# A change to a kernel

A Trainium2 kernel in raw Bass. Each change is traced through the code before it is run; then its result is given, and at the end why.

## The inputs

The reference program's inputs, by name, type and shape:

~~~text
x: float32 [64, 128, 128]
adj: float32 [128, 128]
L0_gnn_Wg0: float32 [128, 128]
L0_gnn_bg0: float32 [128]
L0_gnn_Wg1: float32 [128, 128]
L0_gnn_bg1: float32 [128]
L0_gnn_Wih: float32 [4, 512, 128]
L0_gnn_Whh: float32 [4, 512, 128]
L0_gnn_bih: float32 [4, 512]
L0_gnn_bhh: float32 [4, 512]
L1_gnn_W1: float32 [128, 128]
L1_gnn_b1: float32 [128]
L1_gnn_W2: float32 [128, 128]
L1_gnn_b2: float32 [128]
L2_gnn_W: float32 [3, 128, 128]
L2_gnn_bias: float32 [128]
L3_gnn_Wqkv: float32 [128, 384]
L3_gnn_Wo: float32 [128, 128]
~~~

## The kernel

This version passes the check below. Parts that the changes do not touch are left out, as marked.

~~~python
from contextlib import ExitStack
import concourse.bass as bass
from concourse import mybir
F32 = mybir.dt.float32
ALU = mybir.AluOpType
ACT = mybir.ActivationFunctionType
AX = mybir.AxisListType
N = 128
GB = 4
GW = GB * N
SKIPS = 4
PTS = 16
SWEEPS = 2
RQI = 2
LN_EPS = 1e-5
NEG = -1e30
TINY = 1e-30
GUARD = 1e-20
EPS_LAPACK = 2.0 ** -24
def build(nc, x, adj, Wg0, bg0, Wg1, bg1, Wih, Whh, bih, bhh, W1, b1, W2, b2, W3, b3, Wqkv, Wo, out):
    B = x.shape[0]
    G = B // GB
    T = B * N
    with ExitStack() as ctx:
        sbuf = lambda name, shape: ctx.enter_context(nc.sbuf_tensor(name, shape, F32))
        sem = lambda name: ctx.enter_context(nc.semaphore(name))
        bank = [ctx.enter_context(nc.psum_tensor(f"bank{i}", [128, 512], F32)) for i in range(8)]
        ident, ones, below, sub = (sbuf(n, [N, N]) for n in
            ("ident", "ones", "below", "sub"))
        iota_f = sbuf("iota_f", [N, N])
        iota_p = sbuf("iota_p", [N, 1])
        half = sbuf("half", [N, GB])
        nhalf = sbuf("nhalf", [N, GB])
        adj_sb, adjT = sbuf("adj_sb", [N, N]), sbuf("adjT", [N, N])
        adj3T = sbuf("adj3T", [N, 3 * N])
        mask = sbuf("mask", [N, N])
        AQ = sbuf("AQ", [N, 2 * N])
        lap, deg_row = sbuf("lap", [N, N]), sbuf("deg_row", [N, N])
        colw = sbuf("colw", [N, 3])
        masks = sbuf("masks", [N, N, 2])
        hs = sbuf("hs", [N, 24])
        D_rep, E_rep, NE2 = sbuf("D_rep", [N, N]), sbuf("E_rep", [N, N]), sbuf("NE2", [N, N])
        shifts = sbuf("shifts", [N, PTS])
        steps_f = sbuf("steps_f", [N, PTS])
        pivots = sbuf("pivots", [N, N, PTS])
        recip = sbuf("recip", [N, 2, PTS])
        cnt = sbuf("cnt", [N, PTS])
        cmpb = sbuf("cmpb", [N, N, PTS])
        QFB = sbuf("QFB", [N, 2, N])
        RFB = sbuf("RFB", [N, 2, N])
        gam, onehot, dxs = sbuf("gam", [N, N]), sbuf("onehot", [N, N]), sbuf("dxs", [N, N])
        zdn, zup, zt = sbuf("zdn", [N, N]), sbuf("zup", [N, N]), sbuf("zt", [N, N])
        es = sbuf("es", [N, 64])
        VT, U, UT = sbuf("VT", [N, N]), sbuf("U", [N, N]), sbuf("UT", [N, N])
# ... lines 55 to 61 left out
        NPG = 4 * SKIPS
# ... lines 63 to 75 left out
        NA = ("agg", "lin", "lin1", "mix")
# ... lines 77 to 79 left out
        cmp_read = sem("cmp_read")
        waited = sem("waited")
        aggA = [cell[:, (3 * L + 0) * GW:(3 * L + 1) * GW] for L in range(2)]
        linA = [cell[:, (3 * L + 1) * GW:(3 * L + 2) * GW].rearrange("p (b n) -> p b n", n=N) for L in range(2)]
        lin1A = [cell[:, (3 * L + 2) * GW:(3 * L + 3) * GW].rearrange("p (b n) -> p b n", n=N) for L in range(2)]
        def slots(t, n):
            return [t[:, i * GW:(i + 1) * GW].rearrange("p (b n) -> p b n", n=N) for i in range(n)]
# ... lines 87 to 98 left out
        NB = ("back", "agg", "lin", "lout", "spec", "split0", "split1", "split2", "mixs", "xT", "qk", "val", "score",
# ... lines 100 to 103 left out
        LN = [{n: sem(f"ln{i}_{n}") for n in ("in", "stat", "aggr", "ve", "rstd", "out")} for i in range(4)]
        out_stored = [sem("out_stored0"), sem("out_stored1")]
        FUNC = {0: ACT.Sigmoid, 1: ACT.Sigmoid, 2: ACT.Tanh, 3: ACT.Sigmoid}
        ORDER = {3: (0, 2, 3), 4: (0, 2, 1, 3)}
# ... lines 108 to 110 left out
        def halves(eng, body):
            body(0, True, False, 1)
            body(2, True, True, 2)
            with eng.Fori(4, G - 1, 2) as g:
                body(g, True, True, 0)
            body(G, False, True, 0)
        def windows(p, g, s):
            v4 = hid[:, :].rearrange("p (b t) -> p b t", t=N)[:, :, 0:N // p * p]
            v4 = v4.rearrange("p b (w q) -> p b w q", q=p)
            return v4[:, bass.ds(g * PER[p], PER[p]), :, s]
        def cells(t, p, g, lane):
            W = PER[p] * (N // p)
            return t[:, lane * W:(lane + 1) * W] if p == 1 else t[:, bass.ds(g * W, W)]
        def pairs(eng, n, body):
            body(0, True)
            with eng.Fori(2, n - 1, 2) as g:
                body(g, False)
        PER = {1: GB, 2: 2 * GB, 3: 2 * GB, 4: 4 * GB}
        stages, units, ngates = [], 0, 0
        for p in range(1, SKIPS + 1):
            for s in range(p):
                ng = 3 if s == 0 else 4
                stages.append((p, s, PER[p], N // p, ng, units, ngates))
                units += B // PER[p]
                ngates += ng * (B // PER[p])
        UNITS, NGATES = units, ngates
        const_ready = sem("const_ready")
        e_vec, e_ten, e_pool = sem("e_vec"), sem("e_ten"), sem("e_pool")
        S = {n: sem(n) for n in ("hh_step", "sums_done", "norm_done", "pcol_done", "prep_done", "vp_done", "vrep_done")}
        step_sems = range(S["hh_step"].num, S["vrep_done"].num + 1)
        assert len(step_sems) == len(S)
        S.update({n: sem(n) for n in ("col_ready", "ns_ready", "v_ready", "vp_in", "qrep_done", "q_upd")})
        NSTEP, UNROLL = N - 2, 7
        assert NSTEP % UNROLL == 0
        eig_done = sem("eig_done")
        stored = sem("stored")
        S_rq = {n: sem("rq_" + n) for n in ("n2", "rn")}
        rq_chain, sw_chain = sem("rq_chain"), sem("sw_chain")
        cmp_ready, cmp_summed = sem("cmp_ready"), sem("cmp_summed")
        lam_in, lam_out, vec_signed, vt_ready = sem("lam_in"), sem("lam_out"), sem("vec_signed"), sem("vt_ready")
        RQ_STEPS = 3 * (N - 1) + 24
        block = ctx.enter_context(nc.Block())
        x_g = x.rearrange("b t d -> t b d")
        out_g = out.rearrange("b t d -> t b d")
        @block.sync
        def _(sp):
            sp.dma_start(adj_sb[:, :], adj).then_inc(ld_adj, 16)
            sp.dma_start(wnat[:, 0:NPG, :], Wih.rearrange("p (g u) i -> u (p g) i", g=4)).then_inc(ld_lstm, 16)
            sp.dma_start(wnat[:, NPG:2 * NPG, :], Whh.rearrange("p (g u) i -> u (p g) i", g=4)).then_inc(ld_lstm, 16)
            sp.dma_start(b_nat[:, 0, :], bih.rearrange("p (g u) -> (p g) u", g=4)).then_inc(ld_lstm, 16)
            sp.dma_start(b_nat[:, 1, :], bhh.rearrange("p (g u) -> (p g) u", g=4)).then_inc(ld_lstm, 16)
            for dst, src in ((Wg0_sb, Wg0), (Wg1_sb, Wg1), (W1_sb, W1), (W2_sb, W2), (Wo_sb, Wo)):
                sp.dma_start(dst[:, :], src).then_inc(ld_w, 16)
            sp.dma_start(W3_sb[:, :, :], W3.rearrange("k f o -> f k o")).then_inc(ld_w, 16)
            sp.dma_start(Wqkv_sb[:, :, :], Wqkv.rearrange("c (k d) -> c k d", k=3)).then_inc(ld_w, 16)
            sp.dma_start(bg0_row[:, :], bg0.unsqueeze(0)).then_inc(ld_w, 16)
            sp.dma_start(bg1_row[:, :], bg1.unsqueeze(0)).then_inc(ld_w, 16)
            sp.dma_start(b1_col[:, :], b1.unsqueeze(1)).then_inc(ld_w, 16)
            sp.dma_start(b2_rep[:, :], b2.unsqueeze(0).broadcast_to([N, N])).then_inc(ld_w, 16)
            sp.dma_start(b3_rep[:, :], b3.unsqueeze(0).broadcast_to([N, N])).then_inc(ld_w, 16)
            def load_first(g, first):
                for L in range(2):
                    if not first:
                        sp.wait_ge(pA["agg"], g + L - 1)
                    sp.dma_start(xs[L][:, :, :], x_g[:, bass.ds((g + L) * GB, GB), :]).then_inc(ld_x[L], 16)
            pairs(sp, G, load_first)
            def load_again(g, first):
                for L in range(2):
                    if first:
                        sp.wait_ge(pA["agg"], G)
                    else:
                        sp.wait_ge(LN[0]["in"], g + L - 1)
                    sp.dma_start(xs[L][:, :, :], x_g[:, bass.ds((g + L) * GB, GB), :]).then_inc(ld_x[L], 16)
            pairs(sp, G, load_again)
        @block.scalar
        def _(act):
            for i in range(8):
                dst = (WihT if i < 4 else WhhT)[:, 4 * (i % 4):4 * (i % 4) + 4, :]
                act.wait_ge(wt_done, i + 1)
                act.activation(dst, bank[4 + i % 4][:, :].rearrange("p (m j) -> p m j", j=N), ACT.Copy)\
                    .then_inc(wt_read, 1)
            act.wait_ge(setup_done, 1)
            act.activation(WqkvT[:, :, :], bank[4][:, 0:3 * N].rearrange("p (m j) -> p m j", j=N), ACT.Copy)\
                .then_inc(setup_read, 1)
            act.wait_ge(setup_done, 2)
            act.activation(b_col[:, :], bank[5][:, 0:NPG], ACT.Copy).then_inc(setup_read, 1)
            act.wait_ge(setup_done, 3)
            act.activation(rows_row[:, :, :], bank[6][0:1, 0:N].unsqueeze(1).broadcast_to([1, GB, N]), ACT.Copy)\
                .then_inc(setup_read, 1)
            act.wait_ge(setup_done, 4)
            act.activation(Wqk[:, :], bank[7][:, 0:N], ACT.Copy).then_inc(setup_read, 1)
            act.activation(Wvo[:, :], bank[7][:, N:2 * N], ACT.Copy).then_inc(setup_read, 1)
            def first_layer(g, first):
                for name, k, func in (("agg", 0, ACT.Copy), ("lin", 1, ACT.Relu), ("lin1", 0, ACT.Copy), ("mix", 1, ACT.Relu)):
                    for L in range(2):
                        src = bank[4 + 2 * L + k][:, :]
                        dst = {"agg": aggA[L], "lin": linA[L], "lin1": lin1A[L],
                               "mix": hid[:, bass.ds((g + L) * GW, GW)]}[name]
                        if name.startswith("lin"):
                            src = src.rearrange("p (b n) -> p b n", n=N)
                        act.wait_ge(pA[name], g + L + 1)
                        act.activation(dst, src, func).then_inc(rA[name], 1)
            pairs(act, G, first_layer)
            for p, s, nb, nw, ng, u0, n0 in stages:
                n = B // nb
                def tanh(g, lane):
                    act.wait_ge(c_done, u0 + g + 1)
                    act.activation(tanhc[lane][:, 0:nb * nw], cells(cell, p, g, lane), ACT.Tanh).then_inc(tanh_done, 1)
                def unit(g, first):
                    for lane in range(2):
                        if not (first and u0 == 0):
                            act.wait_ge(h_done, u0 + g + lane - 1)
                        for k, gate in enumerate(ORDER[ng]):
                            act.wait_ge(gate_done, n0 + (g + lane) * ng + k + 1)
                            act.activation(gates[lane][:, k, 0:nb * nw], bank[4 * lane + k][:, 0:nb * nw], FUNC[gate],
                                           bias=b_col[:, 4 * (p - 1) + gate:4 * (p - 1) + gate + 1])\
                                .then_inc(gate_read, 1)
                        if not (first and lane == 0):
                            tanh(g + lane - 1, 1 - lane)
                pairs(act, n, unit)
                tanh(n - 1, 1)
            def later(g, spectral, attention, first):
                def evac(half, name, dst, k, func=ACT.Copy, **kw):
                    if not (spectral if half == 1 else attention):
                        return
                    for L in range(2):
                        src = byg((bank1 if half == 1 else bank2)(L, k))
                        act.wait_ge(pB[name], g + L + 1 - 2 * (half - 1))
                        act.activation(dst[L], src, func, **kw).then_inc(rB[name], 1)
                evac(2, "split0", Y0, 0)
                evac(2, "split1", Y1, 1)
# ... lines 242 to 247 left out
                if attention:
                    for L in range(2):
                        act.wait_ge(sm_max, g + L - 1)
                        for b in range(GB):
                            ins = act.activation(SC[L][:, b, :], SC[L][:, b, :], ACT.Exp, bias=smax[L][:, b:b + 1],
# ... lines 253 to 255 left out
                if attention:
                    for L in range(2):
                        act.wait_ge(LN[3]["out"], g + L - 1)
                        act.dma_start(out_g[:, bass.ds((g + L - 2) * GB, GB), :], OUTB[L]).then_inc(out_stored[L], 16)
            halves(act, later)
            for L in range(2):
                act.wait_ge(out_stored[L], 16 * (G // 2))
        @block.gpsimd
        def _(pool):
            for t in (ident, sub, below, ones):
                pool.memset(t[:, :], 0.0 if t in (ident, sub) else 1.0).then_inc(e_pool, 1)
            pool.memset(masks[:, :, :], 1.0).then_inc(e_pool, 1)
            pool.memset(half[:, :], 0.5).then_inc(e_pool, 1)
            pool.memset(nhalf[:, :], -0.5).then_inc(e_pool, 1)
# ... lines 270 to 274 left out
                      allow_small_or_imprecise_dtypes=True).then_inc(const_ready, 1)
            pool.wait_ge(e_pool, 7)
            pool.affine_select(out=ident[:, :], in_=ident[:, :], compare_op=ALU.not_equal, fill=1.0, base=0,
                               pattern=[[-1, N]], channel_multiplier=1).then_inc(const_ready, 1)
            pool.affine_select(out=sub[:, :], in_=sub[:, :], compare_op=ALU.not_equal, fill=1.0, base=-1,
                               pattern=[[-1, N]], channel_multiplier=1).then_inc(const_ready, 1)
            pool.affine_select(out=below[:, :], in_=below[:, :], compare_op=ALU.is_gt, fill=0.0, base=0,
                               pattern=[[-1, N]], channel_multiplier=1).then_inc(const_ready, 1)
            pool.affine_select(out=masks[:, :, :], in_=masks[:, :, :], compare_op=ALU.is_gt, fill=0.0, base=-1,
                               pattern=[[-1, N], [1, 2]], channel_multiplier=1).then_inc(const_ready, 1)
            pool.wait_ge(e_vec, 6)
            pool.tensor_tensor(hs[:, 4:5], hs[:, 3:4], nhalf[:, 0:1], ALU.pow).then_inc(e_pool, 1)
            with pool.Fori(0, NSTEP - UNROLL + 1, UNROLL) as k0:
                for i in range(UNROLL):
                    pool.wait_ge(S["ns_ready"], k0 + i + 1)
                    pool.tensor_tensor(hs[:, 9:10], hs[:, 8:9], half[:, 0:1], ALU.pow).then_inc(S["norm_done"], 1)
            pool.wait_ge(e_vec, 3)
            pool.tensor_tensor(adj3T[:, 0:N], adjT[:, :], ident[:, :], ALU.mult).then_inc(e_pool, 1)
            pool.tensor_tensor(adj3T[:, N:2 * N], adjT[:, :], below[:, :], ALU.mult).then_inc(e_pool, 1)
            pool.wait_ge(e_pool, 10)
            pool.tensor_tensor(adj3T[:, 2 * N:3 * N], adjT[:, :], adj3T[:, 0:N], ALU.subtract).then_inc(e_pool, 1)
            pool.wait_ge(e_pool, 11)
            pool.tensor_tensor(adj3T[:, 2 * N:3 * N], adj3T[:, 2 * N:3 * N], adj3T[:, N:2 * N], ALU.subtract)\
                .then_inc(e_pool, 1)
            pool.affine_select(out=mask[:, :], in_=adj_sb[:, :], compare_op=ALU.is_ge, fill=NEG, base=0,
                               pattern=[[-1, N]], channel_multiplier=1).then_inc(e_pool, 1)
            muls = 0
            for p, s, nb, nw, ng, u0, n0 in stages:
                n, W = B // nb, nb * nw
                def hidden(g, lane):
                    pool.wait_ge(tanh_done, u0 + g + 1)
                    o, tc = gates[lane][:, ng - 1, 0:W], tanhc[lane][:, 0:W]
                    if s < p - 1:
                        dst = cells(hprev, p, g, lane)
                    else:
                        dst = windows(p, g, s)
                        o, tc = (a.rearrange("p (b w) -> p b w", w=nw) for a in (o, tc))
                    pool.sem_inc(waited, 1)
                    pool.tensor_tensor(dst, o, tc, ALU.mult).then_inc(h_done, 1)
                def unit(g, first):
                    for lane in range(2):
                        c = cells(cell, p, g + lane, lane)
                        gi, gg, gf = (gates[lane][:, k, 0:W] for k in range(3))
                        pool.wait_ge(gate_read, n0 + (g + lane) * ng + 2)
                        pool.sem_inc(waited, 1)
                        if s == 0:
                            pool.tensor_tensor(c, gi, gg, ALU.mult).then_inc(c_done, 1)
                        else:
                            m = muls + 2 * (g + lane)
                            pool.tensor_tensor(gi, gi, gg, ALU.mult).then_inc(c_mul, 1)
                            pool.wait_ge(gate_read, n0 + (g + lane) * ng + 3)
                            pool.sem_inc(waited, 1)
                            pool.tensor_tensor(c, gf, c, ALU.mult).then_inc(c_mul, 1)
                            pool.wait_ge(c_mul, m + 2)
                            pool.sem_inc(waited, 1)
                            pool.tensor_tensor(c, c, gi, ALU.add).then_inc(c_done, 1)
                        if not (first and lane == 0):
# ... lines 332 to 338 left out
            def later(g, spectral, attention, first):
                def root(i, val):
                    for L in range(2):
                        pool.wait_ge(LN[i]["ve"], val + L)
                        pool.tensor_tensor(rstd[i][L][:, :], ve[i][L][:, :], nhalf[:, 0:GB], ALU.pow)\
                            .then_inc(LN[i]["rstd"], 1)
                if spectral:
                    for L in range(2):
                        if first != 1:
                            pool.wait_ge(pB["back"], g + L - 1)
                            pool.sem_inc(waited, 1)
                        pool.tensor_copy(HS[L], hid[:, bass.ds((g + L) * GW, GW)].rearrange("p (b n) -> p b n", n=N))\
                            .then_inc(hid_copied, 1)
# ... lines 352 to 361 left out
                    root(3, g - 1)
            halves(pool, later)
        @block.tensor
        def _(pe):
            pe.wait_ge(const_ready, 7)
            pe.wait_ge(ld_adj, 16)
            pe.transpose(bank[0][:, 0:N], adj_sb[:, :], ident[:, :]).then_inc(e_ten, 1)
            pe.wait_ge(e_vec, 8)
            pe.matmul(bank[1][:, 0:N], ones[:, :], deg_row[:, :], start=True, stop=True).then_inc(e_ten, 1)
            pe.wait_ge(e_vec, 12)
            pe.transpose(bank[0][:, 0:N], lap[:, :], ident[:, :]).then_inc(e_ten, 1)
            pe.wait_ge(e_vec, 15)
            vcol = hs[:, 12:13]
            vwide = bass.AP(tensor=vcol.tensor, offset=vcol.offset, ap=[list(vcol.ap[0]), [0, N]]) if False else vcol.broadcast_to([N, N])
            xwide = colw[:, 1:2].broadcast_to([N, N])
            pe.wait_ge(S["q_upd"], 1)
            pe.matmul(bank[7][:, 0:N], vwide, AQ[:, N:2 * N], start=True, stop=True).then_inc(S["qrep_done"], 1)
            with pe.Fori(0, NSTEP - UNROLL + 1, UNROLL) as k0:
                for i in range(UNROLL):
                    t = k0 + i + 1
                    pe.wait_ge(S["col_ready"], t)
                    pe.matmul(bank[2][:, 0:3], xwide, colw[:, :], start=True, stop=True).then_inc(S["sums_done"], 1)
                    pe.wait_ge(S["v_ready"], t)
                    pe.matmul(bank[3][:, 0:1], AQ[:, 0:N], vcol, start=True, stop=True).then_inc(S["pcol_done"], 1)
                    pe.matmul(bank[5][:, 0:N], vwide, AQ[:, 0:N], start=True, stop=True).then_inc(S["prep_done"], 1)
                    pe.wait_ge(S["vp_in"], t)
                    pe.matmul(bank[6][:, 0:1], ones[:, :], hs[:, 16:17], start=True, stop=True).then_inc(S["vp_done"], 1)
                    pe.transpose(bank[4][:, 0:N], vwide, ident[:, :]).then_inc(S["vrep_done"], 1)
                    pe.wait_ge(S["q_upd"], t + 1)
                    pe.matmul(bank[7][:, 0:N], vwide, AQ[:, N:2 * N], start=True, stop=True).then_inc(S["qrep_done"], 1)
            pe.wait_ge(e_vec, 17)
            pe.matmul(bank[0][:, 0:N], ones[:, :], gam[:, :], start=True, stop=True)
            pe.matmul(bank[0][:, N:2 * N], ones[:, :], dxs[:, :], start=True, stop=True).then_inc(e_ten, 1)
            pe.wait_ge(ld_lstm, 64)
            for i in range(8):
                if i >= 4:
                    pe.wait_ge(wt_read, i - 3)
                for m in range(4):
                    mm = pe.transpose(bank[4 + i % 4][:, m * N:(m + 1) * N], wnat[:, 4 * i + m, :], ident[:, :])
                mm.then_inc(wt_done, 1)
            pe.wait_ge(ld_w, 16 * 12)
            pe.wait_ge(wt_read, 5)
# ... lines 404 to 407 left out
            pe.matmul(bank[5][:, 0:NPG], b_nat[:, 0, :], ident[0:NPG, 0:NPG], start=True, stop=False)
            pe.matmul(bank[5][:, 0:NPG], b_nat[:, 1, :], ident[0:NPG, 0:NPG], start=False, stop=True).then_inc(setup_done, 1)
            pe.wait_ge(wt_read, 7)
            pe.matmul(bank[6][0:1, 0:N], ones[:, 0:1], adjT[:, :], start=True, stop=True).then_inc(setup_done, 1)
            pe.wait_ge(wt_read, 8)
            pe.wait_ge(setup_read, 1)
# ... lines 414 to 416 left out
            def first_layer(g, first):
# ... lines 418 to 423 left out
                for L in range(2):
# ... lines 425 to 427 left out
                    pe.matmul(bk(L, 1)[:, :], bg0_row[:, :], rows_row[:, :, :].rearrange("p b n -> p (b n)"), start=True, stop=False)
                    pe.matmul(bk(L, 1)[:, :], Wg0_sb[:, :], aggA[L], start=False, stop=True).then_inc(pA["lin"], 1)
                for L in range(2):
                    pe.wait_ge(rA["lin"], g + L + 1)
# ... lines 432 to 449 left out
            for q, (p, s, nb, nw, ng, u0, n0) in enumerate(stages):
                n, W = B // nb, nb * nw
                fewer = min(ng, stages[q - 1][4]) if q else ng
                def unit(g, first):
                    for lane in range(2):
# ... lines 455 to 467 left out
                        if s > 0:
                            pe.wait_ge(h_done, u0 - n + u + 1)
                            for k, gate in enumerate(ORDER[ng]):
                                pe.matmul(out_k[k], WhhT[:, 4 * (p - 1) + gate, :], cells(hprev, p, u, lane),
                                          start=False, stop=True).then_inc(gate_done, 1)
                pairs(pe, n, unit)
                h_base[p] = u0
            pe.wait_ge(gate_read, NGATES)
            pe.wait_ge(lam_in, 1)
            pe.matmul(bank[2][:, 0:1], ones[:, :], es[:, 20:21], start=True, stop=True).then_inc(lam_out, 1)
            pe.wait_ge(vec_signed, 1)
            pe.transpose(bank[3][:, 0:N], zt[:, :], ident[:, :]).then_inc(e_ten, 1)
            pe.wait_ge(vt_ready, 1)
            pe.matmul(bank[4][:, 0:N], AQ[:, N:2 * N], VT[:, :], start=True, stop=True)
            pe.matmul(bank[5][:, 0:N], VT[:, :], AQ[:, N:2 * N], start=True, stop=True).then_inc(e_ten, 1)
            pe.wait_ge(eig_done, 1)
            pe.wait_ge(e_pool, 13)
            flat = lambda a: a.rearrange("p b n -> p (b n)")
            def later(g, spectral, attention, first):
                one = lambda L: g + L + 1
                two = lambda L: g + L - 1
                def each(half, name, k, lhsT, rhs, waits):
                    if not (spectral if half == 1 else attention):
                        return
                    for L in range(2):
                        for s in waits:
                            pe.wait_ge(s, (one if half == 1 else two)(L))
                        bk = (bank1 if half == 1 else bank2)(L, k)
                        for b in range(GB):
# ... lines 497 to 502 left out
                def whole(half, name, k, lhsT, src, waits):
                    if not (spectral if half == 1 else attention):
                        return
                    for L in range(2):
                        for s in waits:
                            pe.wait_ge(s, (one if half == 1 else two)(L))
                        bk = (bank1 if half == 1 else bank2)(L, k)
                        pe.matmul(bk[:, :], lhsT, flat(src[L]), start=True, stop=True).then_inc(pB[name], 1)
# ... lines 511 to 536 left out
        def _(v):
            n = [0]
            def step(ins):
                n[0] += 1
                ins.then_inc(e_vec, 1)
                v.wait_ge(e_vec, n[0])
# ... lines 543 to 550 left out
            step(v.scalar_tensor_tensor(hs[:, 5:6], hs[:, 0:1], hs[:, 1:2], hs[:, 2:3], ALU.add, ALU.subtract))
            step(v.tensor_scalar(hs[:, 3:4], hs[:, 5:6], TINY, None, ALU.max))
            v.wait_ge(e_pool, 8)
            step(v.scalar_tensor_tensor(hs[:, 6:7], hs[:, 5:6], 0.0, hs[:, 4:5], ALU.is_gt, ALU.mult))
            step(v.tensor_scalar(deg_row[:, :], ident[:, :], hs[:, 6:7], None, ALU.mult))
            step(v.scalar_tensor_tensor(lap[:, :], ident[:, :], hs[:, 5:6], adj_sb[:, :], ALU.mult, ALU.subtract))
            step(v.tensor_scalar(lap[:, :], lap[:, :], hs[:, 6:7], None, ALU.mult))
            v.wait_ge(e_ten, 2)
            step(v.tensor_tensor(lap[:, :], lap[:, :], bank[1][:, 0:N], ALU.mult))
            step(v.tensor_copy(AQ[:, N:2 * N], ident[:, :]))
            v.wait_ge(e_ten, 3)
            step(v.tensor_tensor(AQ[:, 0:N], lap[:, :], bank[0][:, 0:N], ALU.add))
            step(v.tensor_scalar(AQ[:, 0:N], AQ[:, 0:N], 0.5, None, ALU.mult))
            A, QT = AQ[:, 0:N], AQ[:, N:2 * N]
            tail, norm2, alpha = (bank[2][:, i:i + 1] for i in range(3))
            x, vc = colw[:, 1:2], hs[:, 12:13]
            ns4, norm, sgn, negflag, subsgn, abs_a, nsmin, den, ntau, u1, u1t, w0, u2, vp_in = (
                hs[:, i:i + 1] for i in (8, 9, 10, 11, 15, 17, 14, 18, 19, 20, 21, 22, 23, 16))
            def update_q(k):
                v.wait_ge(S["qrep_done"], k + 1)
                return v.scalar_tensor_tensor(QT, bank[7][:, 0:N], u1, QT, ALU.mult, ALU.add).then_inc(S["q_upd"], 1)
            def householder(k, i, c):
                def own(ins):
                    nonlocal c
                    c += 1
                    ins.then_inc(S["hh_step"], 1)
                    return c
                v.tensor_tensor(colw[:, 0:2], masks[:, bass.ds(k, 1), :].rearrange("p a b -> p (a b)"),
                                AQ[:, bass.ds(k, 1)].broadcast_to([N, 2]), ALU.mult).then_inc(S["col_ready"], 1)
                v.wait_ge(S["sums_done"], i + 1)
                v.tensor_scalar(ns4, norm2, 4.0, None, ALU.mult).then_inc(S["ns_ready"], 1)
                at_sgn = own(v.tensor_scalar(sgn, alpha, 0.0, 0.5, ALU.is_ge, ALU.subtract))
                v.tensor_scalar(negflag, tail, 0.0, -1.0, ALU.is_gt, ALU.mult)
                v.tensor_scalar(nsmin, norm2, TINY, None, ALU.max)
                v.wait_ge(S["hh_step"], at_sgn)
                v.tensor_scalar(subsgn, colw[:, 2:3], sgn, None, ALU.mult)
                at_sub = own(v.tensor_tensor(abs_a, alpha, sgn, ALU.mult))
                update_q(k)
                v.wait_ge(S["hh_step"], at_sub)
                v.wait_ge(S["norm_done"], i + 1)
                v.scalar_tensor_tensor(vc, subsgn, norm, x, ALU.mult, ALU.add).then_inc(S["v_ready"], 1)
                at = own(v.scalar_tensor_tensor(den, abs_a, norm, nsmin, ALU.mult, ALU.add))
                v.tensor_copy(colw[:, 2:3], sub[:, bass.ds(k + 1, 1)])
                v.wait_ge(S["hh_step"], at)
                at = own(v.reciprocal(den, den))
                v.wait_ge(S["pcol_done"], i + 1)
                v.tensor_tensor(vp_in, vc, bank[3][:, 0:1], ALU.mult).then_inc(S["vp_in"], 1)
                v.wait_ge(S["hh_step"], at)
                at = own(v.tensor_tensor(ntau, den, negflag, ALU.mult))
                v.wait_ge(S["hh_step"], at)
                at = own(v.tensor_tensor(u1, vc, ntau, ALU.mult))
                v.tensor_tensor(w0, bank[3][:, 0:1], ntau, ALU.mult)
                v.wait_ge(S["hh_step"], at)
                v.tensor_tensor(u1t, u1, ntau, ALU.mult)
                v.wait_ge(S["prep_done"], i + 1)
                at = own(v.scalar_tensor_tensor(A, bank[5][:, 0:N], u1, A, ALU.mult, ALU.add))
                v.wait_ge(S["hh_step"], at)
                v.wait_ge(S["vp_done"], i + 1)
                at = own(v.scalar_tensor_tensor(u2, u1t, bank[6][:, 0:1], w0, ALU.mult, ALU.add))
                v.wait_ge(S["vrep_done"], i + 1)
                v.wait_ge(S["hh_step"], at)
                at = own(v.scalar_tensor_tensor(A, bank[4][:, 0:N], u2, A, ALU.mult, ALU.add))
                v.wait_ge(S["hh_step"], at)
                return c
            v.memset(hs[:, 12:13], 0.0).then_inc(S["q_upd"], 1)
            v.memset(u1, 0.0)
            step(v.tensor_copy(colw[:, 2:3], sub[:, 0:1]))
            with v.Fori(0, NSTEP - UNROLL + 1, UNROLL) as k0:
                c = 0
                for i in range(UNROLL):
                    c = householder(k0 + i, i, c)
                v.sem_clear(step_sems)
            update_q(NSTEP)
            v.wait_ge(S["q_upd"], NSTEP + 2)
            step(v.tensor_tensor(gam[:, :], A, ident[:, :], ALU.mult))
            step(v.tensor_tensor(dxs[:, :], A, sub[:, :], ALU.mult))
            v.wait_ge(e_ten, 4)
            step(v.tensor_copy(D_rep[:, :], bank[0][:, 0:N]))
            step(v.tensor_copy(E_rep[:, :], bank[0][:, N:2 * N]))
            step(v.tensor_tensor(NE2[:, :], E_rep[:, :], E_rep[:, :], ALU.mult))
            step(v.tensor_scalar(NE2[:, :], NE2[:, :], TINY, -1.0, ALU.max, ALU.mult))
            step(v.tensor_scalar(zdn[:, :], E_rep[:, :], -1.0, None, ALU.mult))
            step(v.tensor_tensor(zdn[:, :], zdn[:, :], E_rep[:, :], ALU.max))
            step(v.tensor_copy(zup[:, 0:1], zdn[:, 0:1]))
            step(v.tensor_tensor(zup[:, 1:N], zdn[:, 1:N], zdn[:, 0:N - 1], ALU.add))
# ... lines 636 to 645 left out
            H = N // 2
            SWEEP_STEPS = 2 * (H - 1) + 1 + 6
            def sweep(base):
                c = [0]
                def inc(ins):
                    c[0] += 1
                    ins.then_inc(sw_chain, 1)
                def wait():
                    v.wait_ge(sw_chain, base + c[0])
# ... lines 655 to 706 left out
                def link(ins):
                    c[0] += 1
                    ins.then_inc(rq_chain, 1)
                    v.wait_ge(rq_chain, base + c[0])
# ... lines 711 to 751 left out
            with v.Fori(0, RQI) as r:
                b0 = v.snap(r * RQ_STEPS)
                got = twisted(b0)
                v.reciprocal(es[:, 14:15], es[:, 10:11]).then_inc(rq_chain, 1)
                v.wait_ge(rq_chain, b0 + got + 1)
                v.scalar_tensor_tensor(es[:, 6:7], es[:, 12:13], es[:, 14:15], es[:, 5:6], ALU.mult, ALU.add).then_inc(rq_chain, 1)
                v.wait_ge(rq_chain, b0 + got + 2)
                v.tensor_scalar(es[:, 5:6], es[:, 6:7], es[:, 0:1], es[:, 7:8], ALU.max, ALU.min).then_inc(rq_chain, 1)
                v.wait_ge(rq_chain, b0 + got + 3)
            assert got + 3 == RQ_STEPS, got
# ... lines 762 to 764 left out
            step(v.tensor_scalar(es[:, 19:20], es[:, 5:6], -1.0, None, ALU.mult))
            v.tensor_scalar(es[:, 20:21], es[:, 5:6], ident[:, N - 1:N], None, ALU.mult).then_inc(lam_in, 1)
            cuts = [64, 32, 96, 16, 48, 80, 112]
            step(v.tensor_scalar(onehot[:, :], E_rep[:, :], 0.0, 2.0, ALU.is_ge, ALU.mult))
# ... lines 769 to 786 left out
            def choose(dst, cond, a, b):
                step(v.tensor_tensor(es[:, 58:59], a, b, ALU.subtract))
                step(v.scalar_tensor_tensor(dst, es[:, 58:59], cond, b, ALU.mult, ALU.add))
# ... lines 790 to 798 left out
            step(v.tensor_scalar(e(37), e(37), -1.0, None, ALU.mult))
            v.tensor_scalar(zt[:, :], zt[:, :], e(37), None, ALU.mult).then_inc(vec_signed, 1)
            v.wait_ge(e_ten, 5)
            v.tensor_copy(VT[:, :], bank[3][:, 0:N]).then_inc(vt_ready, 1)
# ... lines 803 to 805 left out
            def later(g, spectral, attention, first):
                def val(i, L):
                    return g + L + 1 if i < 2 else g + L - 1
                def norm_in(i, L, src):
# ... lines 810 to 814 left out
                    v.wait_ge(sm["stat"], val(i, L))
                    v.sem_inc(waited, 1)
                    for b in range(GB):
                        ins = v.bn_aggr(mv[i][L][:, b, :], stats[L][:, b, :])
# ... lines 819 to 821 left out
                def norm_out(i, src, dst):
                    sm = LN[i]
                    for L in range(2):
                        v.wait_ge(sm["rstd"], val(i, L))
                        for b in range(GB):
                            ins = v.tensor_scalar(dst[L][:, b, :], src[L][:, b, :], mv[i][L][:, b, 0:1],
                                                  rstd[i][L][:, b:b + 1], ALU.subtract, ALU.mult)
                        ins.then_inc(sm["out"], 1)
# ... lines 830 to 850 left out
                if attention:
                    for L in range(2):
# ... lines 853 to 856 left out
                        v.wait_ge(sm_in, val(2, L))
                        v.tensor_reduce(smax[L][:, :], SC[L], AX.X, ALU.max, negate=True).then_inc(sm_max, 1)
                if spectral:
                    for L in range(2):
# ... lines 861 to 863 left out
                if attention:
                    for L in range(2):
                        v.wait_ge(sm_exp, val(2, L))
                        v.reciprocal(srec[L][:, :], ssum[L][:, :]).then_inc(sm_rec, 1)
                    for L in range(2):
                        v.wait_ge(pB["att"], val(2, L))
# ... lines 870 to 885 left out
_INS = ['x', 'adj', 'L0_gnn_Wg0', 'L0_gnn_bg0', 'L0_gnn_Wg1', 'L0_gnn_bg1', 'L0_gnn_Wih', 'L0_gnn_Whh', 'L0_gnn_bih',
        'L0_gnn_bhh', 'L1_gnn_W1', 'L1_gnn_b1', 'L1_gnn_W2', 'L1_gnn_b2', 'L2_gnn_W', 'L2_gnn_bias', 'L3_gnn_Wqkv',
        'L3_gnn_Wo']
def kernel(**inputs):
# ... lines 890 to 895 left out
    for name in _INS:
        a = _np.ascontiguousarray(inputs[name])
        arrays[f"in_{name}_dram"] = a
        args.append(nc.dram_tensor(f"in_{name}_dram", a.shape, _mybir.dt.from_np(a.dtype), kind="ExternalInput").ap())
    shape = inputs["x"].shape
    args.append(nc.dram_tensor("out_0_dram", shape, _mybir.dt.float32, kind="ExternalOutput").ap())
# ... lines 902 to 905 left out
~~~

## The check

Each version is built for the chip and then run in the instruction-level simulator with its race detector on. The run must end, and the outputs must be finite and agree with the reference within bounds. A version can fail by a data race, a semaphore race, a deadlock, NaN or inf, wrong values, a read of memory that it has not written, or a refusal by the build. The simulator fills memory that was never written with NaN and refuses most reads of bytes that still belong to an earlier tile.

## Change 1, to the kernel above

~~~diff
--- before.py
+++ after.py
@@ -15,6 +15,7 @@
 LN_EPS = 1e-5
 NEG = -1e30
 TINY = 1e-30
+HUGE = 1e30
 GUARD = 1e-20
 EPS_LAPACK = 2.0 ** -24
 def build(nc, x, adj, Wg0, bg0, Wg1, bg1, Wih, Whh, bih, bhh, W1, b1, W2, b2, W3, b3, Wqkv, Wo, out):
@@ -36,8 +37,11 @@
         mask = sbuf("mask", [N, N])
         AQ = sbuf("AQ", [N, 2 * N])
         lap, deg_row = sbuf("lap", [N, N]), sbuf("deg_row", [N, N])
-        colw = sbuf("colw", [N, 3])
+        hcol = sbuf("hcol", [N, 8])
+        by_norm, found = sbuf("by_norm", [N, 6]), sbuf("found", [N, 6])
+        q_add = sbuf("q_add", [N, N])
         masks = sbuf("masks", [N, N, 2])
+        v_rep = sbuf("v_rep", [N, N])
         hs = sbuf("hs", [N, 24])
         D_rep, E_rep, NE2 = sbuf("D_rep", [N, N]), sbuf("E_rep", [N, N]), sbuf("NE2", [N, N])
         shifts = sbuf("shifts", [N, PTS])
@@ -134,12 +138,13 @@
                 units += B // PER[p]
                 ngates += ng * (B // PER[p])
         UNITS, NGATES = units, ngates
+        u1 = hs[:, 20:21]
         const_ready = sem("const_ready")
         e_vec, e_ten, e_pool = sem("e_vec"), sem("e_ten"), sem("e_pool")
-        S = {n: sem(n) for n in ("hh_step", "sums_done", "norm_done", "pcol_done", "prep_done", "vp_done", "vrep_done")}
-        step_sems = range(S["hh_step"].num, S["vrep_done"].num + 1)
+        S = {n: sem(n) for n in ("hh_step", "sums_done", "norm_done", "xrep_copied", "xA_done", "Arow_done", "Ax_done")}
+        step_sems = range(S["hh_step"].num, S["Ax_done"].num + 1)
         assert len(step_sems) == len(S)
-        S.update({n: sem(n) for n in ("col_ready", "ns_ready", "v_ready", "vp_in", "qrep_done", "q_upd")})
+        S.update({n: sem(n) for n in ("col_ready", "A_ready", "ns_ready", "v_ready", "xrep_done", "qrep_done", "q_scaled", "q_upd")})
         NSTEP, UNROLL = N - 2, 7
         assert NSTEP % UNROLL == 0
         eig_done = sem("eig_done")
@@ -184,6 +189,17 @@
             pairs(sp, G, load_again)
         @block.scalar
         def _(act):
+            def scale_q(k):
+                act.wait_ge(S["qrep_done"], k + 1)
+                act.activation(q_add[:, :], bank[7][:, 0:N], ACT.Copy, scale=u1).then_inc(S["q_scaled"], 1)
+            with act.Fori(0, NSTEP - UNROLL + 1, UNROLL) as k0:
+                for i in range(UNROLL):
+                    k = k0 + i
+                    act.wait_ge(S["xrep_done"], k + 1)
+                    act.wait_ge(S["A_ready"], k + 1)
+                    act.activation(v_rep[:, :], bank[4][:, 0:N], ACT.Copy).then_inc(S["xrep_copied"], 1)
+                    scale_q(k)
+            scale_q(NSTEP)
             for i in range(8):
                 dst = (WihT if i < 4 else WhhT)[:, 4 * (i % 4):4 * (i % 4) + 4, :]
                 act.wait_ge(wt_done, i + 1)
@@ -284,10 +300,15 @@
                                pattern=[[-1, N], [1, 2]], channel_multiplier=1).then_inc(const_ready, 1)
             pool.wait_ge(e_vec, 6)
             pool.tensor_tensor(hs[:, 4:5], hs[:, 3:4], nhalf[:, 0:1], ALU.pow).then_inc(e_pool, 1)
+            def add_q(k):
+                pool.wait_ge(S["q_scaled"], k + 1)
+                pool.tensor_tensor(AQ[:, N:2 * N], AQ[:, N:2 * N], q_add[:, :], ALU.add).then_inc(S["q_upd"], 1)
             with pool.Fori(0, NSTEP - UNROLL + 1, UNROLL) as k0:
                 for i in range(UNROLL):
                     pool.wait_ge(S["ns_ready"], k0 + i + 1)
                     pool.tensor_tensor(hs[:, 9:10], hs[:, 8:9], half[:, 0:1], ALU.pow).then_inc(S["norm_done"], 1)
+                    add_q(k0 + i)
+            add_q(NSTEP)
             pool.wait_ge(e_vec, 3)
             pool.tensor_tensor(adj3T[:, 0:N], adjT[:, :], ident[:, :], ALU.mult).then_inc(e_pool, 1)
             pool.tensor_tensor(adj3T[:, N:2 * N], adjT[:, :], below[:, :], ALU.mult).then_inc(e_pool, 1)
@@ -371,24 +392,22 @@
             pe.wait_ge(e_vec, 12)
             pe.transpose(bank[0][:, 0:N], lap[:, :], ident[:, :]).then_inc(e_ten, 1)
             pe.wait_ge(e_vec, 15)
-            vcol = hs[:, 12:13]
-            vwide = bass.AP(tensor=vcol.tensor, offset=vcol.offset, ap=[list(vcol.ap[0]), [0, N]]) if False else vcol.broadcast_to([N, N])
-            xwide = colw[:, 1:2].broadcast_to([N, N])
+            e_wide, x_wide, v_wide = (a.broadcast_to([N, N]) for a in (hcol[:, 0:1], hcol[:, 2:3], found[:, 0:1]))
             pe.wait_ge(S["q_upd"], 1)
-            pe.matmul(bank[7][:, 0:N], vwide, AQ[:, N:2 * N], start=True, stop=True).then_inc(S["qrep_done"], 1)
+            pe.matmul(bank[7][:, 0:N], v_wide, AQ[:, N:2 * N], start=True, stop=True).then_inc(S["qrep_done"], 1)
             with pe.Fori(0, NSTEP - UNROLL + 1, UNROLL) as k0:
                 for i in range(UNROLL):
                     t = k0 + i + 1
                     pe.wait_ge(S["col_ready"], t)
-                    pe.matmul(bank[2][:, 0:3], xwide, colw[:, :], start=True, stop=True).then_inc(S["sums_done"], 1)
+                    pe.matmul(bank[2][:, 0:3], x_wide, hcol[:, 0:3], start=True, stop=True).then_inc(S["sums_done"], 1)
+                    pe.transpose(bank[4][:, 0:N], x_wide, ident[:, :]).then_inc(S["xrep_done"], 1)
+                    pe.wait_ge(S["A_ready"], t)
+                    pe.matmul(bank[5][:, 0:N], x_wide, AQ[:, 0:N], start=True, stop=True).then_inc(S["xA_done"], 1)
+                    pe.matmul(bank[1][:, 0:N], e_wide, AQ[:, 0:N], start=True, stop=True).then_inc(S["Arow_done"], 1)
+                    pe.matmul(bank[3][:, 0:1], AQ[:, 0:N], hcol[:, 2:3], start=True, stop=True).then_inc(S["Ax_done"], 1)
                     pe.wait_ge(S["v_ready"], t)
-                    pe.matmul(bank[3][:, 0:1], AQ[:, 0:N], vcol, start=True, stop=True).then_inc(S["pcol_done"], 1)
-                    pe.matmul(bank[5][:, 0:N], vwide, AQ[:, 0:N], start=True, stop=True).then_inc(S["prep_done"], 1)
-                    pe.wait_ge(S["vp_in"], t)
-                    pe.matmul(bank[6][:, 0:1], ones[:, :], hs[:, 16:17], start=True, stop=True).then_inc(S["vp_done"], 1)
-                    pe.transpose(bank[4][:, 0:N], vwide, ident[:, :]).then_inc(S["vrep_done"], 1)
                     pe.wait_ge(S["q_upd"], t + 1)
-                    pe.matmul(bank[7][:, 0:N], vwide, AQ[:, N:2 * N], start=True, stop=True).then_inc(S["qrep_done"], 1)
+                    pe.matmul(bank[7][:, 0:N], v_wide, AQ[:, N:2 * N], start=True, stop=True).then_inc(S["qrep_done"], 1)
             pe.wait_ge(e_vec, 17)
             pe.matmul(bank[0][:, 0:N], ones[:, :], gam[:, :], start=True, stop=True)
             pe.matmul(bank[0][:, N:2 * N], ones[:, :], dxs[:, :], start=True, stop=True).then_inc(e_ten, 1)
@@ -562,65 +581,88 @@
             step(v.tensor_tensor(AQ[:, 0:N], lap[:, :], bank[0][:, 0:N], ALU.add))
             step(v.tensor_scalar(AQ[:, 0:N], AQ[:, 0:N], 0.5, None, ALU.mult))
             A, QT = AQ[:, 0:N], AQ[:, N:2 * N]
-            tail, norm2, alpha = (bank[2][:, i:i + 1] for i in range(3))
-            x, vc = colw[:, 1:2], hs[:, 12:13]
-            ns4, norm, sgn, negflag, subsgn, abs_a, nsmin, den, ntau, u1, u1t, w0, u2, vp_in = (
-                hs[:, i:i + 1] for i in (8, 9, 10, 11, 15, 17, 14, 18, 19, 20, 21, 22, 23, 16))
-            def update_q(k):
-                v.wait_ge(S["qrep_done"], k + 1)
-                return v.scalar_tensor_tensor(QT, bank[7][:, 0:N], u1, QT, ALU.mult, ALU.add).then_inc(S["q_upd"], 1)
+            alpha, tail, norm2 = (bank[2][:, i:i + 1] for i in range(3))
+            xA, Arow, Ax = bank[5], bank[1], bank[3][:, 0:1]
+            ns4, norm, nbig, xAx, sgcol, ntau, Av, z, u2, u1s = (
+                hs[:, i:i + 1] for i in (8, 9, 10, 11, 12, 13, 14, 15, 16, 17))
+            mV, mA, mA0, mvA = (hs[:, i:i + 2] for i in (0, 2, 4, 6))
+            without = hcol[:, 2:8]
+            v_, s_, vk, den, vAv, vAk = (found[:, i:i + 1] for i in range(6))
+            sgn = by_norm[:, 1:2]
             def householder(k, i, c):
                 def own(ins):
                     nonlocal c
                     c += 1
                     ins.then_inc(S["hh_step"], 1)
                     return c
-                v.tensor_tensor(colw[:, 0:2], masks[:, bass.ds(k, 1), :].rearrange("p a b -> p (a b)"),
-                                AQ[:, bass.ds(k, 1)].broadcast_to([N, 2]), ALU.mult).then_inc(S["col_ready"], 1)
+                at_k1, masks_k1 = (lambda t: t[:, bass.ds(k + 1, 1)]), masks[:, bass.ds(k + 1, 1), :].rearrange("p a b -> p (a b)")
                 v.wait_ge(S["sums_done"], i + 1)
                 v.tensor_scalar(ns4, norm2, 4.0, None, ALU.mult).then_inc(S["ns_ready"], 1)
-                at_sgn = own(v.tensor_scalar(sgn, alpha, 0.0, 0.5, ALU.is_ge, ALU.subtract))
-                v.tensor_scalar(negflag, tail, 0.0, -1.0, ALU.is_gt, ALU.mult)
-                v.tensor_scalar(nsmin, norm2, TINY, None, ALU.max)
-                v.wait_ge(S["hh_step"], at_sgn)
-                v.tensor_scalar(subsgn, colw[:, 2:3], sgn, None, ALU.mult)
-                at_sub = own(v.tensor_tensor(abs_a, alpha, sgn, ALU.mult))
-                update_q(k)
-                v.wait_ge(S["hh_step"], at_sub)
+                v.tensor_scalar(by_norm[:, 1:3], alpha.broadcast_to([N, 2]), 0.0, 0.5, ALU.is_ge, ALU.subtract)
+                at = own(v.tensor_scalar(nbig, tail, 0.0, -HUGE, ALU.is_le, ALU.mult))
+                v.tensor_copy(hcol[:, 4:5], alpha)
+                v.wait_ge(S["hh_step"], at)
+                v.tensor_scalar(hcol[:, 5:6], norm2, -1.0, nbig, ALU.mult, ALU.add)
+                v.tensor_scalar(by_norm[:, 3:4], alpha, sgn, -1.0, ALU.mult, ALU.mult)
+                v.tensor_scalar(by_norm[:, 0:1], hcol[:, 0:1], sgn, None, ALU.mult)
+                v.wait_ge(S["A_ready"], k + 1)
+                v.tensor_scalar(mA0, masks_k1, at_k1(AQ), None, ALU.mult)
+                v.tensor_scalar(sgcol, at_k1(AQ), sgn, None, ALU.mult)
+                v.wait_ge(S["xA_done"], i + 1)
+                v.tensor_scalar(by_norm[:, 4:5], at_k1(xA), sgn, 2.0, ALU.mult, ALU.mult)
+                v.tensor_copy(hcol[:, 7:8], at_k1(xA))
+                v.wait_ge(S["xrep_copied"], i + 1)
+                at_xAx = own(v.scalar_tensor_tensor(zt[:, :], xA[:, 0:N], 1.0, v_rep[:, :], ALU.mult, ALU.mult, accum_out=xAx))
+                v.wait_ge(S["Arow_done"], i + 1)
+                v.tensor_scalar(by_norm[:, 5:6], at_k1(Arow), sgn, None, ALU.mult)
+                v.wait_ge(S["hh_step"], at_xAx)
+                v.tensor_copy(hcol[:, 0:1], at_k1(sub))
+                at = own(v.tensor_scalar(hcol[:, 6:7], at_k1(Arow), norm2, xAx, ALU.mult, ALU.add))
+                v.wait_ge(S["q_scaled"], k + 1)
                 v.wait_ge(S["norm_done"], i + 1)
-                v.scalar_tensor_tensor(vc, subsgn, norm, x, ALU.mult, ALU.add).then_inc(S["v_ready"], 1)
-                at = own(v.scalar_tensor_tensor(den, abs_a, norm, nsmin, ALU.mult, ALU.add))
-                v.tensor_copy(colw[:, 2:3], sub[:, bass.ds(k + 1, 1)])
                 v.wait_ge(S["hh_step"], at)
-                at = own(v.reciprocal(den, den))
-                v.wait_ge(S["pcol_done"], i + 1)
-                v.tensor_tensor(vp_in, vc, bank[3][:, 0:1], ALU.mult).then_inc(S["vp_in"], 1)
+                at = own(v.scalar_tensor_tensor(found[:, :], by_norm[:, :], norm, without, ALU.mult, ALU.add))
                 v.wait_ge(S["hh_step"], at)
-                at = own(v.tensor_tensor(ntau, den, negflag, ALU.mult))
+                own(v.reciprocal(ntau, den))
+                at = own(v.tensor_scalar(hs[:, 18:20], found[:, 4:6], v_, None, ALU.mult))
+                v.tensor_scalar(mV, masks_k1, vk, None, ALU.mult)
+                v.tensor_tensor(at_k1(v_rep), at_k1(v_rep), s_, ALU.add).then_inc(S["v_ready"], 1)
+                v.wait_ge(S["Ax_done"], i + 1)
+                at_Av = own(v.scalar_tensor_tensor(Av, sgcol, norm, Ax, ALU.mult, ALU.add))
                 v.wait_ge(S["hh_step"], at)
-                at = own(v.tensor_tensor(u1, vc, ntau, ALU.mult))
-                v.tensor_tensor(w0, bank[3][:, 0:1], ntau, ALU.mult)
+                v.tensor_scalar(u1, v_, ntau, None, ALU.mult)
+                at_mv = own(v.tensor_scalar(mvA, masks_k1, hs[:, 19:20], None, ALU.mult))
+                v.wait_ge(S["hh_step"], at_Av)
+                at = own(v.scalar_tensor_tensor(z, hs[:, 18:19], ntau, Av, ALU.mult, ALU.add))
                 v.wait_ge(S["hh_step"], at)
-                v.tensor_tensor(u1t, u1, ntau, ALU.mult)
-                v.wait_ge(S["prep_done"], i + 1)
-                at = own(v.scalar_tensor_tensor(A, bank[5][:, 0:N], u1, A, ALU.mult, ALU.add))
+                v.tensor_scalar(u2, z, ntau, None, ALU.mult)
+                v.tensor_scalar(u1s, u1, s_, None, ALU.mult)
+                at = own(v.scalar_tensor_tensor(mA, mvA, ntau, mA0, ALU.mult, ALU.add))
                 v.wait_ge(S["hh_step"], at)
-                v.wait_ge(S["vp_done"], i + 1)
-                at = own(v.scalar_tensor_tensor(u2, u1t, bank[6][:, 0:1], w0, ALU.mult, ALU.add))
-                v.wait_ge(S["vrep_done"], i + 1)
+                if i == UNROLL - 1:
+                    v.sem_clear(step_sems)
+                    c = 0
+                v.scalar_tensor_tensor(hcol[:, 1:3], mV, u2, mA, ALU.mult, ALU.add).then_inc(S["col_ready"], 1)
+                at = own(v.scalar_tensor_tensor(A, xA[:, 0:N], u1, A, ALU.mult, ALU.add))
                 v.wait_ge(S["hh_step"], at)
-                at = own(v.scalar_tensor_tensor(A, bank[4][:, 0:N], u2, A, ALU.mult, ALU.add))
+                at = own(v.scalar_tensor_tensor(A, Arow[:, 0:N], u1s, A, ALU.mult, ALU.add))
                 v.wait_ge(S["hh_step"], at)
+                v.scalar_tensor_tensor(A, v_rep[:, :], u2, A, ALU.mult, ALU.add).then_inc(S["A_ready"], 1)
                 return c
-            v.memset(hs[:, 12:13], 0.0).then_inc(S["q_upd"], 1)
+            v.memset(hcol[:, 3:4], 0.0)
             v.memset(u1, 0.0)
-            step(v.tensor_copy(colw[:, 2:3], sub[:, 0:1]))
+            v.tensor_copy(hcol[:, 0:1], sub[:, 0:1])
+            v.memset(found[:, :], 0.0).then_inc(S["q_upd"], 1)
+            step(v.tensor_tensor(hcol[:, 1:3], masks[:, 0, :], AQ[:, 0:1].broadcast_to([N, 2]), ALU.mult))
+            v.sem_inc(S["col_ready"], 1)
+            v.sem_inc(S["A_ready"], 1)
+            v.sem_inc(S["hh_step"], 2)
             with v.Fori(0, NSTEP - UNROLL + 1, UNROLL) as k0:
-                c = 0
+                c = 2
                 for i in range(UNROLL):
                     c = householder(k0 + i, i, c)
-                v.sem_clear(step_sems)
-            update_q(NSTEP)
+                assert c == 2
+            v.wait_ge(S["A_ready"], NSTEP + 1)
             v.wait_ge(S["q_upd"], NSTEP + 2)
             step(v.tensor_tensor(gam[:, :], A, ident[:, :], ALU.mult))
             step(v.tensor_tensor(dxs[:, :], A, sub[:, :], ALU.mult))
~~~

### Trace

1. The hunks in order.
 - `HUGE` is a new constant. `colw` becomes `hcol` [128,8]; `by_norm`, `found` [128,6], `q_add` and `v_rep` [128,128] are new.
 - `u1 = hs[:, 20:21]` is now shared between engines. The step semaphores are renamed, and `A_ready`, `xrep_done`, `q_scaled` are added.
 - ScalarE gets a loop (bank 4 to `v_rep`, bank 7 times `u1` to `q_add`) and a trailing `scale_q(NSTEP)`.
 - GpSimd gets `add_q`, which adds `q_add` into `AQ[:, N:2N]` and increments `q_upd`.
 - TensorE writes banks 2, 4, 5, 1, 3 and 7 from `hcol`, `AQ` and `found`.
 - VectorE's `householder` is rewritten, and the clear moves inside it.

2. Semaphore clear. At i=6 VectorE has waited `sums_done`, `norm_done`, `xrep_copied`, `xA_done`, `Arow_done` and `Ax_done` at 7, and `hh_step` at its full count (the `mA` one). The clear follows, then `col_ready` and `A_ready`, which alone permit the next round of increments. Two more `own` calls leave c=2, matching `c = 2` at loop entry and the opening `v.sem_inc(S["hh_step"], 2)`. The clear is ordered on both sides.

3. Counts and deadlock.
 - First trip: `col_ready`=1 and `A_ready`=1 from the sem_incs. `q_upd`=1 from the memset of `found` gives `qrep_done`=1. ScalarE k=0 then gives `q_scaled`=1, and GpSimd gives `q_upd`=2. VectorE needs `q_scaled` 1, and TensorE needs `v_ready` 1 and `q_upd` 2.
 - Middle trip, k=60: `q_scaled` 61 needs `qrep_done` 61, issued in TensorE's trip t=60, so no cycle.
 - Last: `qrep_done` 127, `q_scaled` 127, `q_upd` 128 = NSTEP+2; `A_ready` ends at 127 = NSTEP+1. Everything is reached.
 - The step count is unchanged: the `hcol` step replaces the `colw` step as number 15, and gam and dxs remain 16 and 17.

4. Arithmetic. `masks` gives tail in slot 0 and x in slot 1, so bank 2 holds alpha, tail and norm2 in the order unpacked. `norm` is 2|x| and `sgn` ±0.5, so `s_` is ±|x|. `found` becomes v, s, v[k+1], -(|alpha||x|+norm2)+nbig, vAv and (vA)[k+1]. `ntau` is then -2/|v|². With tail 0, den is near -1e30, so `ntau` is about -1e-30 and finite. The three updates of A sum to HAH, and the next column `mV*u2+mA` matches. The largest index is k+1=126, inside `masks`, `sub` and the banks.

5. Initialised bytes. `hcol[:, 3:4]` is memset; columns 0 to 2 are set before step 15; columns 4 to 7 are written before `found` is formed. All `by_norm` columns are written in each trip. `u1` and `found` are memset before the first Q use. Every read has its writer.

6. Operand legality. No VectorE instruction takes two PSUM tensors: in `hcol[:, 6:7]` the input is bank 1, and `norm2` and `xAx` are pointer scalars, which the Trainium skill's PSUM page does not count. GpSimd touches only SBUF. The ScalarE `scale=u1` is a legal [128,1] pointer. A pointer scalar with a register offset, `at_k1(AQ)`, is used; the Trainium skill does not say whether the builder refuses it, so no verdict rests on that. New SBUF use is about 1.1 KiB per partition, too small to decide anything.

7. PSUM and buffer reuse.
 - Bank 4 is rewritten after `col_ready`, which follows VectorE's wait on `xrep_copied`.
 - Banks 5, 1 and 3 are rewritten after `A_ready`, which follows VectorE's last reads.
 - Bank 2's reads precede `col_ready`.
 - Bank 7 is rewritten after `q_upd`, which follows `q_scaled`.
 - `v_rep` is rewritten by ScalarE only after `A_ready`, so the final A update has read it.
 - `hcol[:, 0:1]` is overwritten after `Arow_done`. `hcol[:, 1:3]` is overwritten after `Ax_done`.
 - `found` is overwritten after `q_scaled`, hence after TensorE read `v_wide`.

8. VectorE read-after-write on itself: `sgn` is covered by the wait on `nbig`, `xAx` by `at_xAx`, `found` by its own wait, `ntau` and `hs[:, 18:20]` by `at`, and `mvA` and `u1` by the wait on z's count. None is bare.

9. `u1` across engines. VectorE writes it with `v.tensor_scalar(u1, v_, ntau, None, ALU.mult)`; ScalarE reads it with `scale=u1`. Write after read: step k's write follows `v.wait_ge(S["q_scaled"], k + 1)`, so the earlier read is finished. Read after write: does ScalarE's read wait for the value? The increment of `v_ready` is on the `at_k1(v_rep)` instruction, which comes before the `Ax_done` wait and the `u1` write. `v_ready` therefore does not cover `u1`.

10. Inside the loop. `scale_q(k+1)` is preceded in ScalarE's program by waits on `xrep_done` k+2 and `A_ready` k+2. `A_ready` k+2 comes from step k's last A update, after `u1` was written and after `hh_step` waits covering it. For k=0 and for k=60 the read is ordered through that wait, not through `qrep_done`.

11. After the loop. ScalarE's last loop trip is k=125, with `A_ready` ≥ 126, which step 124 supplied. Then `scale_q(NSTEP)` waits only on `qrep_done` ≥ 127. TensorE issues that matmul in t=126 after `v_ready` ≥ 126 and `q_upd` ≥ 127. `v_ready` 126 comes from step 125's `v_rep` write. `q_upd` 127 comes from `add_q(125)`, behind `q_scaled` 126, which precedes step 125's `found`. Neither chain includes step 125's `u1` write.

12. Could another wait order it? VectorE's wait on `Ax_done` before `Av` orders VectorE after TensorE, not the reverse. `A_ready` 127 is awaited only by VectorE itself, after the loop. The engines run independently except through semaphores, as the Trainium skill's architecture overview states. So the write of `hs[:, 20:21]` in step 125 and ScalarE's final read of those bytes have no order between them. An early read would use step 124's `u1` for the last Q update.

13. Weighing. The clear, counts, algebra and PSUM reuse close on the printed lines. One fault remains: the last `scale=u1` read, with no `A_ready` wait in front of it. It lacks an ordering edge on every schedule, so the race detector should meet it whatever the timing, ahead of any comparison of values. The forecast is a data race on `u1`.

Verdict before the run: it fails with a data race (chance of passing: 6 in 100).

### Result

The version failed with a data race.

~~~text
RaceCondition: Single-core race (core 0)
READ(hs) without proper synchronization with prior op WRITE(hs) which is DVE instruction #3916, but this READ is only synchronized with DVE instructions through #3914.
Prior Instruction I-3940 : DVE TensorScalarPtr wait:S[hh_step]>=80 out=[dt.float32@hs_set+20:[[24, 128], [1, 1]]] in=[dt.float32@found_set:[[6, 128], [1, 1]], dt.float32@hs_set+13:[[24, 128], [1, 1]]] op0=AluOpType.mult reverse0=False op1=AluOpType.bypass reverse1=False apply_transpose=False is_tensor_scalar_addr=False is_scalar_tensor_tensor=False is_tensor_tensor_scan=False negate_second_output=False 
Current Instruction I-188 : ACT Activation wait:S[qrep_done]>=127 out=[dt.float32@q_add_set:[[128, 128], [1, 128]]] in=[dt.float32@bank7_set:[[512, 128], [1, 128]], 0, dt.float32@hs_set+20:[[24, 128], [1, 1]], 0] func=ActivationFunctionType.Copy  update:S[q_scaled]++1
~~~

## Trying a fix

Step 11 found it: I-188, waiting `qrep_done` 127, reads `hs+20` (`u1`); DVE #3916 writes it. Coverage ends at #3914, the `v_rep` instruction carrying `v_ready`. A repair must order that last read after the write; ScalarE awaiting `A_ready` 127 does so without delaying `v_ready`.

~~~diff
--- before.py
+++ after.py
@@ -200,4 +200,5 @@
                     act.activation(v_rep[:, :], bank[4][:, 0:N], ACT.Copy).then_inc(S["xrep_copied"], 1)
                     scale_q(k)
+            act.wait_ge(S["A_ready"], NSTEP + 1)
             scale_q(NSTEP)
             for i in range(8):
~~~

`A_ready` 127 comes from step 125's last update of A, behind the `hh_step` waits that cover `u1`. That step needs only `q_scaled` 126, so the new wait closes no cycle, and `A_ready` lies outside the cleared range. Reads inside the loop already have this edge. The remaining risk is a second fault, chiefly in numerical agreement, which the race stopped the run from reaching; it looks small. Chance of passing: 88 in 100.

The patched version passed the check.

The pass confirms that the added wait closes the race and that no second fault fails the check; the patched version was not run on a chip. It cures the fault and keeps the change. The last scaling now waits for step 125's three updates of A as well. In the forecast, "needs only `q_scaled` 126" is too narrow: that step also waits on `xrep_copied` 7, which ScalarE's loop supplies before the new wait.

## Why change 1 failed

The rule is the message's, and step 12 gives its ground: engines synchronise only through semaphores, so a signal raised before a write does not publish it. In the original kernel VectorE itself read `u1` in `update_q`, after `hh_step` waits on the write. A chip can be harmed: an early read scales the last Q update with step 124's `u1` (not run).

The trace in hindsight. The forecast was right. Steps 9 to 12 decided it and hold.

Step 5 is false in "columns 0 to 2 are set before step 15". Only `hcol[:, 0:1]` is; `hcol[:, 1:3]` is written by step 15 itself, and `col_ready` is raised after that step's wait, so nothing breaks.

The recounted values 126, 127 and 128 hold. Step 6 leaves the register-offset pointer scalar open; the build and the patched version's pass settle it for the builder. Steps 9 to 12 rest on printed lines alone; the number 15 in step 3 also counts steps in left-out lines.

To carry over. When work moves to another engine and a loop-top wait orders its operands, check that the extra call after the loop has a wait covering the last trip's write. Check too that the semaphore it relies on is incremented at or after that write.
